# A change to a kernel

A Trainium2 kernel in Tile for eight cores. Each change is traced through the code before it is run; then its result is given, and at the end why.

## The inputs

From the reference program:

~~~python
kernel_name = 'mk_decoder_postln_d1_seqx_r4_54f300'
~~~

The reference program's inputs, by name, type and shape, before any split over the cores:

~~~text
x: bfloat16 [1, 2048, 256]
ctx_1024: bfloat16 [1, 1601, 256]
L0_attn_wq: bfloat16 [256, 256]
L0_attn_bq: bfloat16 [256]
L0_attn_wk: bfloat16 [256, 256]
L0_attn_bk: bfloat16 [256]
L0_attn_wv: bfloat16 [256, 256]
L0_attn_bv: bfloat16 [256]
L0_attn_wo: bfloat16 [256, 256]
L0_attn_bo: bfloat16 [256]
L0_xattn_learnable_matrix: bfloat16 [256, 256]
L0_ffn_shared_w1: bfloat16 [1024, 256]
L0_ffn_shared_w2: bfloat16 [256, 1024]
L0_ffn_experts_w1: bfloat16 [8, 1024, 256]
L0_ffn_experts_w2: bfloat16 [8, 256, 1024]
L0_ffn_gate_w: bfloat16 [8, 256]
~~~

## The kernel

This version passes the check below.

~~~python
import numpy as np
from concourse import mybir, bass
import ml_dtypes
BF = mybir.dt.bfloat16
F32 = mybir.dt.float32
AF = mybir.ActivationFunctionType
OP = mybir.AluOpType
PSUM = bass.MemoryType.PSUM
NKB = 16
UNITS = [[k] for k in range(8)] + [[8, 9], [10, 11, 12], [13, 14, 15]]
def input_shard_spec():
    return {}
def _mask_table():
    k = np.arange(128)[None, :, None]
    i = np.arange(16)[None, None, :]
    r = np.arange(8)[:, None, None]
    m = (k <= 8 * i + r).astype(np.float32)
    m = np.tile(m[:, :, None, :], (1, 1, 4, 1)).reshape(8, 128, 64)
    return m.astype(ml_dtypes.bfloat16)
def kernel(tc, ins, outs):
    nc = tc.nc
    V, A, PE, G, SP = nc.vector, nc.scalar, nc.tensor, nc.gpsimd, nc.sync
    x = ins["x"]
    ctx = ins["ctx_1024"]
    masks_d = nc.inline_tensor(_mask_table(), name="masks_d")
    ident_d = nc.inline_tensor(np.eye(128).astype(ml_dtypes.bfloat16), name="ident_d")
    par = (np.arange(128) % 32) // 16
    pm_d = nc.inline_tensor(
        np.stack([(par == 0) * 0.25, (par == 1) * 0.25], 1).astype(np.float32), name="pm_d"
    )
    pid = SP.partition_id()
    from contextlib import ExitStack
    es = ExitStack()
    with es:
        cp = es.enter_context(tc.tile_pool(name="const", bufs=1))
        wp = es.enter_context(tc.tile_pool(name="wts", bufs=1))
        sb = es.enter_context(tc.tile_pool(name="sb", bufs=1))
        TT = sb.tile([128, 2, 1664], BF, name="TT")
        Tn = sb.tile([128, 13, 256], BF, name="Tn")
        Lm = cp.tile([128, 2, 256], BF, name="Lm")
        ident = cp.tile([128, 128], BF, name="ident")
        A.dma_start(out=Lm[:], in_=ins["L0_xattn_learnable_matrix"].rearrange("(c p) d -> p c d", p=128))
        for c in range(2):
            w = 800
            SP.dma_start_transpose(out=TT[:, :, c * w:(c + 1) * w], in_=ctx[0, c * w:(c + 1) * w, :])
        for c in range(2):
            A.dma_start(out=TT[:, c, 1600:1601], in_=ctx[0, 1600:1601, c * 128:(c + 1) * 128].rearrange("a p -> p a"))
        xT = sb.tile([128, 2, 2048], BF, name="xT")
        xl = sb.tile([128, 2, 256], BF, name="xl")
        xlT = sb.tile([128, 2, 256], BF, name="xlT")
        xv = x[0].rearrange("(t p e) d -> e p t d", p=128, e=8)
        SP.dma_start(out=xl[:], in_=xv[bass.ds(pid, 1)].rearrange("e p t d -> p (e t) d"))
        for c in range(4):
            SP.dma_start_transpose(out=xT[:, :, c * 512:(c + 1) * 512], in_=x[0, c * 512:(c + 1) * 512, :])
        A.dma_start(out=ident[:], in_=ident_d[:, :])
        wq = cp.tile([128, 2, 256], BF, name="wq")
        wk = cp.tile([128, 2, 256], BF, name="wk")
        wv = cp.tile([128, 2, 256], BF, name="wv")
        for t, n in ((wq, "wq"), (wk, "wk"), (wv, "wv")):
            A.dma_start(out=t[:], in_=ins["L0_attn_" + n].rearrange("(c p) d -> p c d", p=128))
        bq = cp.tile([128, 2], BF, name="bq")
        bk = cp.tile([128, 2], BF, name="bk")
        pm = cp.tile([128, 2], F32, name="pm")
        bqf = cp.tile([128, 2], F32, name="bqf")
        bkf = cp.tile([128, 2], F32, name="bkf")
        G.dma_start(out=bq[:], in_=ins["L0_attn_bq"].rearrange("(c p) -> p c", p=128))
        G.dma_start(out=bk[:], in_=ins["L0_attn_bk"].rearrange("(c p) -> p c", p=128))
        G.dma_start(out=pm[:], in_=pm_d[:, :])
        bvb = cp.tile([128, 256], BF, name="bvb")
        G.dma_start(out=bvb[:], in_=ins["L0_attn_bv"][:].partition_broadcast(128))
        bo = cp.tile([1, 256], BF, name="bo")
        G.dma_start(out=bo[:], in_=ins["L0_attn_bo"].rearrange("(a d) -> a d", a=1))
        mask = cp.tile([128, 64], BF, name="mask")
        SP.dma_start(out=mask[:], in_=masks_d[bass.ds(pid, 1)].rearrange("e p f -> p (e f)"))
        A.dma_start(out=Tn[:, 0:12, :], in_=ctx[0, 0:1536, :].rearrange("(k p) d -> p k d", p=128))
        A.dma_start(out=Tn[0:65, 12, :], in_=ctx[0, 1536:1601, :])
        ones1 = cp.tile([1, 128], BF, name="ones1")
        G.memset(ones1[:], 1.0)
        Vaug = sb.tile([128, 16, 16, 32], BF, name="Vaug")
        G.memset(Vaug[:, :, :, 16:32], 1.0)
        WoP = cp.tile([128, 4, 256], BF, name="WoP")
        G.memset(WoP[:], 0.0)
        wo_v = ins["L0_attn_wo"].rearrange("(t c d) n -> c d t n", c=4, d=16)
        for c in range(4):
            A.dma_start(out=WoP[32 * c:32 * c + 16, :, :], in_=wo_v[c])
        gwT = cp.tile([128, 2, 8], BF, name="gwT")
        for c in range(2):
            G.dma_start(out=gwT[:, c, :], in_=ins["L0_ffn_gate_w"][:, c * 128:(c + 1) * 128].rearrange("e p -> p e"))
        Id2 = cp.tile([128, 2, 256], BF, name="Id2")
        G.memset(Id2[:], 0.0)
        for c in range(2):
            G.tensor_copy(Id2[:, c, c * 128:(c + 1) * 128], ident[:])
        W1T = wp.tile([128, 2, 9, 1024], BF, name="W1T")
        W2T = wp.tile([128, 8, 9, 256], BF, name="W2T")
        for e in range(9):
            s1 = ins["L0_ffn_shared_w1"][:, :] if e == 0 else ins["L0_ffn_experts_w1"][e - 1]
            s2 = ins["L0_ffn_shared_w2"][:, :] if e == 0 else ins["L0_ffn_experts_w2"][e - 1]
            SP.dma_start_transpose(out=W1T[:, :, e, :], in_=s1)
            SP.dma_start_transpose(out=W2T[:, :, e, :], in_=s2)
        V.tensor_copy(bqf[:], bq[:])
        V.tensor_copy(bkf[:], bk[:])
        tact = sb.tile([128, 13, 256], BF, name="tact")
        Mb = cp.tile([128, 2, 256], BF, name="Mb")
        KT = sb.tile([128, 2, 2048], BF, name="KT")
        Qp = sb.tile([128, 2, 2, 256], BF, name="Qp")
        oT = sb.tile([128, 4, 256], BF, name="oT")
        onr = sb.tile([128, 2, 16, 32], BF, name="onr")
        G.memset(onr[:], 0.0)
        with tc.tile_pool(name="pts", bufs=4) as pts, \
                tc.tile_pool(name="psS", bufs=2, space=PSUM) as psS, \
                tc.tile_pool(name="psO", bufs=1, space=PSUM) as psO, \
                tc.tile_pool(name="psM", bufs=2, space=PSUM) as psM:
            for kp in range(7):
                n = 2 if kp < 6 else 1
                m = 128 if kp < 6 else 65
                t = psM.tile([128, 512], F32, name="pm")
                for j in range(n):
                    kt = 2 * kp + j
                    for c in range(2):
                        PE.matmul(t[0:m, j * 256:(j + 1) * 256], TT[:, c, kt * 128:kt * 128 + m], Lm[:, c, :], start=(c == 0), stop=(c == 1))
                A.activation(tact[0:m, 2 * kp:2 * kp + n, :], t[0:m, 0:n * 256], AF.Gelu)
            pq = psM.tile([128, 512], BF, name="pm")
            for t in range(2):
                for c in range(2):
                    PE.transpose(pq[:, c * 256 + t * 128:c * 256 + t * 128 + 128], xl[:, t, c * 128:(c + 1) * 128], ident[:])
            V.tensor_copy(xlT[:], pq[:])
            for h in range(2):
                q = psM.tile([128, 512], F32, name="pm")
                for c in range(2):
                    PE.matmul(q[:, 0:256], wq[:, c, h * 128:(h + 1) * 128], xlT[:, c, :], start=(c == 0), stop=(c == 1))
                for e in range(2):
                    V.tensor_scalar(Qp[:, h, e, :], q[:, 0:256], bqf[:, h:h + 1], pm[:, e:e + 1], OP.add, OP.mult)
            def kproj(h, ch):
                t = psM.tile([128, 512], F32, name="pm")
                for c in range(2):
                    PE.matmul(t[:], wk[:, c, h * 128:(h + 1) * 128], xT[:, c, ch * 512:(ch + 1) * 512], start=(c == 0), stop=(c == 1))
                V.tensor_scalar(KT[:, h, ch * 512:(ch + 1) * 512], t[:], bkf[:, h:h + 1], None, OP.add)
            def vproj(kb0):
                t = psM.tile([128, 512], F32, name="pm")
                for j in range(2):
                    kb = kb0 + j
                    for c in range(2):
                        PE.matmul(t[:, j * 256:(j + 1) * 256], xT[:, c, kb * 128:(kb + 1) * 128], wv[:, c, :], start=(c == 0), stop=(c == 1))
                for j in range(2):
                    V.tensor_tensor(Vaug[:, kb0 + j, :, 0:16], t[:, j * 256:(j + 1) * 256].rearrange("p (h d) -> p h d", h=16), bvb[:].rearrange("p (h d) -> p h d", h=16), OP.add)
            for h in range(2):
                po = psO.tile([128, 2, 512], F32, name="po")
                pend = []
                def pv(item):
                    pt, kbs, p = item
                    off = 0
                    for kb in kbs:
                        nq = 256 - 16 * kb
                        for c in range(4):
                            b, e = c // 2, c % 2
                            PE.matmul(po[32 * c:32 * c + 32, p, 16 * kb:256], Vaug[:, kb, 8 * h + 4 * p + c, :],
                                      pt[:, b, off + e * nq:off + (e + 1) * nq], start=(kb == 0), stop=(kb == 15), tile_position=(0, 32 * c))
                        off += 2 * nq
                for u, kbs in enumerate(UNITS):
                    if u in (0, 4, 8, 9):
                        kproj(h, (0, 4, 8, 9).index(u))
                    if h == 0:
                        for kb in kbs:
                            if kb % 2 == 0:
                                vproj(kb)
                    if h == 0 and u == 9:
                        vproj(12)
                    for p in range(2):
                        st = psS.tile([128, 2, 512], F32, name="st")
                        pt = pts.tile([128, 2, 512], BF, name="pt")
                        off = 0
                        for kb in kbs:
                            nq = 256 - 16 * kb
                            for b in range(2):
                                s = 2 * p + b
                                PE.matmul(st[:, b, off:off + 2 * nq], KT[32 * s:32 * s + 32, h, kb * 128:(kb + 1) * 128],
                                          Qp[32 * s:32 * s + 32, h, :, 16 * kb:256], start=True, stop=True, tile_position=(32 * s, 0))
                            off += 2 * nq
                        A.activation(pt[:, :, 0:off], st[:, :, 0:off], AF.Exp)
                        o2 = 0
                        for kb in kbs:
                            nq = 256 - 16 * kb
                            for b in range(2):
                                v = pt[:, b, o2:o2 + 2 * nq].rearrange("p (e q) -> p e q", e=2)[:, :, 0:16]
                                V.tensor_tensor(v, v, mask[:, 0:32].rearrange("p (e q) -> p e q", e=2), OP.mult)
                            o2 += 2 * nq
                        pend.append((pt, kbs, p))
                        if len(pend) > 1:
                            pv(pend.pop(0))
                while pend:
                    pv(pend.pop(0))
                tr = sb.tile([128, 16, 32], F32, name="tr")
                rl = sb.tile([128, 16], F32, name="rl")
                for p in range(2):
                    V.transpose(tr[:, 8 * p:8 * p + 8, :], po[:, p, 0:256])
                V.reciprocal(rl[:], tr[:, :, 16])
                V.tensor_tensor(onr[:, h, :, 0:16], tr[:, :, 0:16], rl[:].unsqueeze(2).to_broadcast([128, 16, 16]), OP.mult)
                V.transpose(oT[:, 2 * h:2 * h + 2, :], onr[:, h, :, :])
            for c in range(2):
                t = psM.tile([128, 512], F32, name="pm")
                for kt in range(13):
                    m = 128 if kt < 12 else 65
                    PE.matmul(t[:, 0:256], tact[0:m, kt, c * 128:(c + 1) * 128], Tn[0:m, kt, :], start=(kt == 0), stop=(kt == 12))
                V.tensor_copy(Mb[:, c, :], t[:, 0:256])
        nhalf = cp.tile([128, 1], F32, name="nhalf")
        G.memset(nhalf[:], -0.5)
        x1 = sb.tile([128, 2, 256], BF, name="x1")
        x1T = sb.tile([128, 2, 256], BF, name="x1T")
        x2 = sb.tile([128, 2, 256], BF, name="x2")
        x2T = sb.tile([128, 2, 256], BF, name="x2T")
        gts = sb.tile([128, 2, 8], F32, name="gts")
        acc = sb.tile([128, 2, 256], F32, name="acc")
        mine = sb.tile([128, 2, 256], BF, name="mine")
        every = sb.tile([128, 2, 8, 256], BF, name="every")
        with tc.tile_pool(name="st", bufs=2) as sp, \
                tc.tile_pool(name="psA", bufs=2, space=PSUM) as psA:
            def ln(dst, src):
                s6 = sp.tile([128, 6], F32, name="s6")
                mv = sp.tile([128, 2], F32, name="mv")
                rs = sp.tile([128, 1], F32, name="rs")
                V.bn_stats(s6[:], src)
                V.bn_aggr(mv[:], s6[:])
                V.tensor_scalar(rs[:], mv[:, 1:2], 1e-5, None, OP.add)
                G.tensor_tensor(rs[:], rs[:], nhalf[:], OP.pow)
                V.tensor_scalar(dst, src, mv[:, 0:1], rs[:], OP.subtract, OP.mult)
            def trp(dst, src, t):
                ps = psA.tile([128, 2, 128], BF, name="tp")
                for c in range(2):
                    PE.transpose(ps[:, c, :], src[:, t, c * 128:(c + 1) * 128], ident[:])
                V.tensor_copy(dst[:, :, t * 128:(t + 1) * 128], ps[:])
            for t in range(2):
                sl = slice(t * 128, (t + 1) * 128)
                pa = psA.tile([128, 256], F32, name="pa")
                for j in range(4):
                    PE.matmul(pa[:], oT[:, j, sl], WoP[:, j, :], start=(j == 0), stop=False)
                for c in range(2):
                    PE.matmul(pa[:], xlT[:, c, sl], Id2[:, c, :], start=False, stop=False)
                PE.matmul(pa[:], ones1[:], bo[:], start=False, stop=True)
                ln(x1[:, t, :], pa[:])
                trp(x1T, x1, t)
                pb = psA.tile([128, 256], F32, name="pa")
                for c in range(2):
                    PE.matmul(pb[:], x1T[:, c, sl], Mb[:, c, :], start=(c == 0), stop=False)
                for c in range(2):
                    PE.matmul(pb[:], x1T[:, c, sl], Id2[:, c, :], start=False, stop=(c == 1))
                ln(x2[:, t, :], pb[:])
                trp(x2T, x2, t)
                pg = psA.tile([128, 256], F32, name="pa")
                for c in range(2):
                    PE.matmul(pg[:, 0:8], x2T[:, c, sl], gwT[:, c, :], start=(c == 0), stop=(c == 1))
                lg = sp.tile([128, 8], F32, name="lg")
                m8 = sp.tile([128, 8], F32, name="m8")
                dx = sp.tile([128, 8], F32, name="dx")
                ex = sp.tile([128, 8], F32, name="ex")
                sm = sp.tile([128, 1], F32, name="sm")
                V.tensor_copy(lg[:], pg[:, 0:8])
                V.max(m8[:], lg[:])
                V.tensor_scalar(dx[:], lg[:], m8[:, 0:1], None, OP.subtract)
                A.activation(ex[:], dx[:], AF.Exp)
                V.scalar_tensor_tensor(ex[:], lg[:], m8[:, 1:2], ex[:], OP.is_ge, OP.mult)
                V.reduce_sum(sm[:], ex[:], axis=mybir.AxisListType.X)
                V.reciprocal(sm[:], sm[:])
                V.tensor_scalar(gts[:, t, :], ex[:], sm[:], None, OP.mult)
        with tc.tile_pool(name="hp", bufs=2) as hp, \
                tc.tile_pool(name="st2", bufs=2) as sp, \
                tc.tile_pool(name="psH", bufs=2, space=PSUM) as psH, \
                tc.tile_pool(name="psY", bufs=2, space=PSUM) as psY:
            for e in range(9):
                hT = hp.tile([128, 8, 256], BF, name="hT")
                for g in range(2):
                    ph = psH.tile([128, 4, 256], F32, name="ph")
                    for i in range(4):
                        hc = 4 * g + i
                        for c in range(2):
                            PE.matmul(ph[:, i, :], W1T[:, c, e, hc * 128:(hc + 1) * 128], x2T[:, c, :], start=(c == 0), stop=(c == 1))
                    A.activation(hT[:, 4 * g:4 * g + 4, :], ph[:], AF.Silu)
                for t in range(2):
                    py = psY.tile([128, 256], F32, name="py")
                    for hc in range(8):
                        PE.matmul(py[:], hT[:, hc, t * 128:(t + 1) * 128], W2T[:, hc, e, :], start=(hc == 0), stop=(hc == 7))
                    if e == 0:
                        V.tensor_tensor(acc[:, t, :], py[:], x2[:, t, :], OP.add)
                    else:
                        V.scalar_tensor_tensor(acc[:, t, :], py[:], gts[:, t, e - 1:e], acc[:, t, :], OP.mult, OP.add)
            for t in range(2):
                s6 = sp.tile([128, 6], F32, name="s6")
                mv = sp.tile([128, 2], F32, name="mv")
                rs = sp.tile([128, 1], F32, name="rs")
                V.bn_stats(s6[:], acc[:, t, :])
                V.bn_aggr(mv[:], s6[:])
                V.tensor_scalar(rs[:], mv[:, 1:2], 1e-5, None, OP.add)
                G.tensor_tensor(rs[:], rs[:], nhalf[:], OP.pow)
                V.tensor_scalar(mine[:, t, :], acc[:, t, :], mv[:, 0:1], rs[:], OP.subtract, OP.mult)
            with tc.collective(replica_groups=[list(range(8))], shared_outs=[every[:]], sems=1) as cc:
                (recv,) = cc.sems
                inc = cc.remote_dma_broadcast_einops(every[:], mine[:], remote_sem=recv, repeat="R p t d -> S p t R d")
                cc.wait_inc(recv, inc, acquire=[every[:]])
            SP.dma_start(out=outs[0][0].rearrange("(t p r) d -> p t r d", t=2, p=128), in_=every[:])
~~~

## The check

Each version is built for the chip and then run in the instruction-level simulator with its race detector on. The run must end, and the outputs must be finite and agree with the reference within bounds. A version can fail by a data race, a semaphore race, a deadlock, NaN or inf, wrong values, a read of memory that it has not written, or a refusal by the build. The simulator fills memory that was never written with NaN and refuses most reads of bytes that still belong to an earlier tile. Tile gives a tile its slot at its first write; tiles of one tag take their slots in the order in which the code first writes them, while other ready work may be reordered; a deadlock over slots is found when the kernel is built.

## Change 1, to the kernel above

~~~diff
--- before.py
+++ after.py
@@ -1,3 +1,4 @@
+from contextlib import ExitStack
 import numpy as np
 from concourse import mybir, bass
 import ml_dtypes
@@ -17,124 +18,119 @@
     m = (k <= 8 * i + r).astype(np.float32)
     m = np.tile(m[:, :, None, :], (1, 1, 4, 1)).reshape(8, 128, 64)
     return m.astype(ml_dtypes.bfloat16)
+def _const_table():
+    par = (np.arange(128) % 32) // 16
+    pm = np.stack([(par == 0) * 0.25, (par == 1) * 0.25], 1)
+    cb = np.eye(256) - 1.0 / 256.0
+    cb = cb.reshape(2, 128, 256).transpose(1, 0, 2).reshape(128, 512)
+    m = np.concatenate([np.eye(128), cb, pm, np.full((128, 128), 1.0 / 256.0)], 1)
+    return m.astype(ml_dtypes.bfloat16)
 def kernel(tc, ins, outs):
     nc = tc.nc
     V, A, PE, G, SP = nc.vector, nc.scalar, nc.tensor, nc.gpsimd, nc.sync
+    ET = mybir.EngineType
     x = ins["x"]
     ctx = ins["ctx_1024"]
     masks_d = nc.inline_tensor(_mask_table(), name="masks_d")
-    ident_d = nc.inline_tensor(np.eye(128).astype(ml_dtypes.bfloat16), name="ident_d")
-    par = (np.arange(128) % 32) // 16
-    pm_d = nc.inline_tensor(
-        np.stack([(par == 0) * 0.25, (par == 1) * 0.25], 1).astype(np.float32), name="pm_d"
-    )
-    pid = SP.partition_id()
-    from contextlib import ExitStack
-    es = ExitStack()
-    with es:
+    const_d = nc.inline_tensor(_const_table(), name="const_d")
+    with ExitStack() as es:
         cp = es.enter_context(tc.tile_pool(name="const", bufs=1))
         wp = es.enter_context(tc.tile_pool(name="wts", bufs=1))
         sb = es.enter_context(tc.tile_pool(name="sb", bufs=1))
+        xT = sb.tile([128, 2, 2048], BF, name="xT")
+        xlT = sb.tile([128, 2, 256], BF, name="xlT")
         TT = sb.tile([128, 2, 1664], BF, name="TT")
         Tn = sb.tile([128, 13, 256], BF, name="Tn")
-        Lm = cp.tile([128, 2, 256], BF, name="Lm")
-        ident = cp.tile([128, 128], BF, name="ident")
-        A.dma_start(out=Lm[:], in_=ins["L0_xattn_learnable_matrix"].rearrange("(c p) d -> p c d", p=128))
-        for c in range(2):
-            w = 800
-            SP.dma_start_transpose(out=TT[:, :, c * w:(c + 1) * w], in_=ctx[0, c * w:(c + 1) * w, :])
-        for c in range(2):
-            A.dma_start(out=TT[:, c, 1600:1601], in_=ctx[0, 1600:1601, c * 128:(c + 1) * 128].rearrange("a p -> p a"))
-        xT = sb.tile([128, 2, 2048], BF, name="xT")
-        xl = sb.tile([128, 2, 256], BF, name="xl")
-        xlT = sb.tile([128, 2, 256], BF, name="xlT")
-        xv = x[0].rearrange("(t p e) d -> e p t d", p=128, e=8)
-        SP.dma_start(out=xl[:], in_=xv[bass.ds(pid, 1)].rearrange("e p t d -> p (e t) d"))
-        for c in range(4):
-            SP.dma_start_transpose(out=xT[:, :, c * 512:(c + 1) * 512], in_=x[0, c * 512:(c + 1) * 512, :])
-        A.dma_start(out=ident[:], in_=ident_d[:, :])
+        W1T = wp.tile([128, 2, 9, 1024], BF, name="W1T")
+        W2T = wp.tile([128, 8, 9, 256], BF, name="W2T")
+        mask = cp.tile([128, 64], BF, name="mask")
+        cst = cp.tile([128, 770], BF, name="cst")
+        ident = cst[:, 0:128]
+        Cb = cst[:, 128:640].rearrange("p (c d) -> p c d", c=2)
+        pm = cst[:, 640:642]
+        avg = cst[:, 642:770]
         wq = cp.tile([128, 2, 256], BF, name="wq")
         wk = cp.tile([128, 2, 256], BF, name="wk")
         wv = cp.tile([128, 2, 256], BF, name="wv")
-        for t, n in ((wq, "wq"), (wk, "wk"), (wv, "wv")):
-            A.dma_start(out=t[:], in_=ins["L0_attn_" + n].rearrange("(c p) d -> p c d", p=128))
+        Lm = cp.tile([128, 2, 256], BF, name="Lm")
         bq = cp.tile([128, 2], BF, name="bq")
         bk = cp.tile([128, 2], BF, name="bk")
-        pm = cp.tile([128, 2], F32, name="pm")
-        bqf = cp.tile([128, 2], F32, name="bqf")
-        bkf = cp.tile([128, 2], F32, name="bkf")
+        bo2 = cp.tile([128, 2], BF, name="bo2")
+        bvb = cp.tile([128, 256], BF, name="bvb")
+        bo = cp.tile([1, 256], BF, name="bo")
+        gwT = cp.tile([128, 2, 8], BF, name="gwT")
+        WoP = cp.tile([128, 4, 256], BF, name="WoP")
+        ones1 = cp.tile([1, 128], BF, name="ones1")
+        nhalf = cp.tile([128, 2], F32, name="nhalf")
+        Vaug = sb.tile([128, 16, 16, 32], BF, name="Vaug")
+        onr = sb.tile([128, 2, 16, 32], BF, name="onr")
+        A.preload_act_table_set("exp_and_others")
+        SP.dma_start_transpose(out=xT[:, :, 0:512], in_=x[0, 0:512, :])
+        pid = SP.partition_id()
+        xv = x[0].rearrange("(t e) d -> e t d", e=8)
+        SP.dma_start_transpose(out=xlT[:], in_=xv[bass.ds(pid, 1)].rearrange("e t d -> (e t) d"))
+        for c in range(1, 4):
+            SP.dma_start_transpose(out=xT[:, :, c * 512:(c + 1) * 512], in_=x[0, c * 512:(c + 1) * 512, :])
+        SP.dma_start(out=mask[:], in_=masks_d[bass.ds(pid, 1)].rearrange("e p f -> p (e f)"))
+        for t, n in ((wk, "wk"), (wq, "wq"), (wv, "wv")):
+            A.dma_start(out=t[:], in_=ins["L0_attn_" + n].rearrange("(c p) d -> p c d", p=128))
+        G.dma_start(out=bk[:], in_=ins["L0_attn_bk"].rearrange("(c p) -> p c", p=128))
         G.dma_start(out=bq[:], in_=ins["L0_attn_bq"].rearrange("(c p) -> p c", p=128))
-        G.dma_start(out=bk[:], in_=ins["L0_attn_bk"].rearrange("(c p) -> p c", p=128))
-        G.dma_start(out=pm[:], in_=pm_d[:, :])
-        bvb = cp.tile([128, 256], BF, name="bvb")
+        G.dma_start(out=cst[:], in_=const_d[:, :])
         G.dma_start(out=bvb[:], in_=ins["L0_attn_bv"][:].partition_broadcast(128))
-        bo = cp.tile([1, 256], BF, name="bo")
-        G.dma_start(out=bo[:], in_=ins["L0_attn_bo"].rearrange("(a d) -> a d", a=1))
-        mask = cp.tile([128, 64], BF, name="mask")
-        SP.dma_start(out=mask[:], in_=masks_d[bass.ds(pid, 1)].rearrange("e p f -> p (e f)"))
-        A.dma_start(out=Tn[:, 0:12, :], in_=ctx[0, 0:1536, :].rearrange("(k p) d -> p k d", p=128))
-        A.dma_start(out=Tn[0:65, 12, :], in_=ctx[0, 1536:1601, :])
-        ones1 = cp.tile([1, 128], BF, name="ones1")
+        V1 = Vaug[:].rearrange("p k h d -> p (k h) d").bitcast(F32)
+        onebits = float(np.array([0x3F803F80], np.uint32).view(np.float32)[0])
+        for j in range(4):
+            V.memset(V1[:, j * 64:(j + 1) * 64, 8:16], onebits)
+        G.memset(WoP[:], 0.0)
+        G.memset(onr[:], 0.0)
         G.memset(ones1[:], 1.0)
-        Vaug = sb.tile([128, 16, 16, 32], BF, name="Vaug")
-        G.memset(Vaug[:, :, :, 16:32], 1.0)
-        WoP = cp.tile([128, 4, 256], BF, name="WoP")
-        G.memset(WoP[:], 0.0)
+        G.memset(nhalf[:], -0.5)
+        G.memset(TT[:, :, 1600:1664], 0.0)
+        G.memset(Tn[64:128, 12, :], 0.0)
+        G.dma_start(out=Lm[:], in_=ins["L0_xattn_learnable_matrix"].rearrange("(c p) d -> p c d", p=128))
+        for c in range(2):
+            SP.dma_start_transpose(out=TT[:, :, c * 800:(c + 1) * 800], in_=ctx[0, c * 800:(c + 1) * 800, :])
+        for c in range(2):
+            G.dma_start(out=TT[:, c, 1600:1601], in_=ctx[0, 1600:1601, c * 128:(c + 1) * 128].rearrange("a p -> p a"))
+        G.dma_start(out=Tn[:, 0:12, :], in_=ctx[0, 0:1536, :].rearrange("(k p) d -> p k d", p=128))
+        G.dma_start(out=Tn[0:65, 12, :], in_=ctx[0, 1536:1601, :])
         wo_v = ins["L0_attn_wo"].rearrange("(t c d) n -> c d t n", c=4, d=16)
         for c in range(4):
-            A.dma_start(out=WoP[32 * c:32 * c + 16, :, :], in_=wo_v[c])
-        gwT = cp.tile([128, 2, 8], BF, name="gwT")
+            G.dma_start(out=WoP[32 * c:32 * c + 16, :, :], in_=wo_v[c])
+        G.dma_start(out=bo2[:], in_=ins["L0_attn_bo"].rearrange("(c p) -> p c", p=128))
+        G.dma_start(out=bo[:], in_=ins["L0_attn_bo"].rearrange("(a d) -> a d", a=1))
         for c in range(2):
             G.dma_start(out=gwT[:, c, :], in_=ins["L0_ffn_gate_w"][:, c * 128:(c + 1) * 128].rearrange("e p -> p e"))
-        Id2 = cp.tile([128, 2, 256], BF, name="Id2")
-        G.memset(Id2[:], 0.0)
-        for c in range(2):
-            G.tensor_copy(Id2[:, c, c * 128:(c + 1) * 128], ident[:])
-        W1T = wp.tile([128, 2, 9, 1024], BF, name="W1T")
-        W2T = wp.tile([128, 8, 9, 256], BF, name="W2T")
         for e in range(9):
             s1 = ins["L0_ffn_shared_w1"][:, :] if e == 0 else ins["L0_ffn_experts_w1"][e - 1]
             s2 = ins["L0_ffn_shared_w2"][:, :] if e == 0 else ins["L0_ffn_experts_w2"][e - 1]
             SP.dma_start_transpose(out=W1T[:, :, e, :], in_=s1)
             SP.dma_start_transpose(out=W2T[:, :, e, :], in_=s2)
-        V.tensor_copy(bqf[:], bq[:])
-        V.tensor_copy(bkf[:], bk[:])
+        tp = sb.tile([128, 13, 256], F32, name="tp")
         tact = sb.tile([128, 13, 256], BF, name="tact")
+        Mf = cp.tile([128, 2, 256], F32, name="Mf")
+        Mh = cp.tile([128, 2, 256], BF, name="Mh")
         Mb = cp.tile([128, 2, 256], BF, name="Mb")
         KT = sb.tile([128, 2, 2048], BF, name="KT")
         Qp = sb.tile([128, 2, 2, 256], BF, name="Qp")
         oT = sb.tile([128, 4, 256], BF, name="oT")
-        onr = sb.tile([128, 2, 16, 32], BF, name="onr")
-        G.memset(onr[:], 0.0)
-        with tc.tile_pool(name="pts", bufs=4) as pts, \
-                tc.tile_pool(name="psS", bufs=2, space=PSUM) as psS, \
+        with tc.tile_pool(name="pts", bufs=6) as pts, \
+                tc.tile_pool(name="psS", bufs=3, space=PSUM) as psS, \
                 tc.tile_pool(name="psO", bufs=1, space=PSUM) as psO, \
-                tc.tile_pool(name="psM", bufs=2, space=PSUM) as psM:
-            for kp in range(7):
-                n = 2 if kp < 6 else 1
-                m = 128 if kp < 6 else 65
-                t = psM.tile([128, 512], F32, name="pm")
-                for j in range(n):
-                    kt = 2 * kp + j
-                    for c in range(2):
-                        PE.matmul(t[0:m, j * 256:(j + 1) * 256], TT[:, c, kt * 128:kt * 128 + m], Lm[:, c, :], start=(c == 0), stop=(c == 1))
-                A.activation(tact[0:m, 2 * kp:2 * kp + n, :], t[0:m, 0:n * 256], AF.Gelu)
-            pq = psM.tile([128, 512], BF, name="pm")
-            for t in range(2):
-                for c in range(2):
-                    PE.transpose(pq[:, c * 256 + t * 128:c * 256 + t * 128 + 128], xl[:, t, c * 128:(c + 1) * 128], ident[:])
-            V.tensor_copy(xlT[:], pq[:])
-            for h in range(2):
-                q = psM.tile([128, 512], F32, name="pm")
-                for c in range(2):
-                    PE.matmul(q[:, 0:256], wq[:, c, h * 128:(h + 1) * 128], xlT[:, c, :], start=(c == 0), stop=(c == 1))
+                tc.tile_pool(name="psM", bufs=1, space=PSUM) as psM, \
+                tc.manual_schedule(engines={ET.PE, ET.Activation}):
+            def qproj(h):
+                q = psS.tile([128, 2, 512], F32, name="st")
+                for c in range(2):
+                    PE.matmul(q[:, 0, 0:256], wq[:, c, h * 128:(h + 1) * 128], xlT[:, c, :], start=(c == 0), stop=(c == 1))
                 for e in range(2):
-                    V.tensor_scalar(Qp[:, h, e, :], q[:, 0:256], bqf[:, h:h + 1], pm[:, e:e + 1], OP.add, OP.mult)
+                    V.tensor_scalar(Qp[:, h, e, :], q[:, 0, 0:256], bq[:, h:h + 1], pm[:, e:e + 1], OP.add, OP.mult)
             def kproj(h, ch):
                 t = psM.tile([128, 512], F32, name="pm")
                 for c in range(2):
                     PE.matmul(t[:], wk[:, c, h * 128:(h + 1) * 128], xT[:, c, ch * 512:(ch + 1) * 512], start=(c == 0), stop=(c == 1))
-                V.tensor_scalar(KT[:, h, ch * 512:(ch + 1) * 512], t[:], bkf[:, h:h + 1], None, OP.add)
+                V.tensor_scalar(KT[:, h, ch * 512:(ch + 1) * 512], t[:], bk[:, h:h + 1], None, OP.add)
             def vproj(kb0):
                 t = psM.tile([128, 512], F32, name="pm")
                 for j in range(2):
@@ -142,131 +138,186 @@
                     for c in range(2):
                         PE.matmul(t[:, j * 256:(j + 1) * 256], xT[:, c, kb * 128:(kb + 1) * 128], wv[:, c, :], start=(c == 0), stop=(c == 1))
                 for j in range(2):
-                    V.tensor_tensor(Vaug[:, kb0 + j, :, 0:16], t[:, j * 256:(j + 1) * 256].rearrange("p (h d) -> p h d", h=16), bvb[:].rearrange("p (h d) -> p h d", h=16), OP.add)
-            for h in range(2):
-                po = psO.tile([128, 2, 512], F32, name="po")
-                pend = []
-                def pv(item):
-                    pt, kbs, p = item
+                    V.tensor_tensor(Vaug[:, kb0 + j, :, 0:16], t[:, j * 256:(j + 1) * 256].rearrange("p (h d) -> p h d", h=16),
+                                    bvb[:].rearrange("p (h d) -> p h d", h=16), OP.add)
+            def tproj(kp):
+                n = min(2, 13 - 2 * kp)
+                t = psM.tile([128, 512], F32, name="pm")
+                for j in range(n):
+                    kt = 2 * kp + j
+                    for c in range(2):
+                        PE.matmul(t[:, j * 256:(j + 1) * 256], TT[:, c, kt * 128:(kt + 1) * 128], Lm[:, c, :], start=(c == 0), stop=(c == 1))
+                V.tensor_copy(tp[:, 2 * kp:2 * kp + n, :], t[:, 0:n * 256])
+            def gelu():
+                A.activation(tact[:, 0:7, :], tp[:, 0:7, :], AF.Gelu)
+                A.activation(tact[:, 7:13, :], tp[:, 7:13, :], AF.Gelu)
+                A.preload_act_table_set("exp_and_others")
+            def mproj(c):
+                t = psM.tile([128, 512], F32, name="pm")
+                for kt in range(13):
+                    PE.matmul(t[:, 0:256], tact[:, kt, c * 128:(c + 1) * 128], Tn[:, kt, :], start=(kt == 0), stop=(kt == 12))
+                V.tensor_copy(Mf[:, c, :], t[:, 0:256])
+                V.tensor_copy(Mh[:, c, :], Mf[:, c, :])
+            def mcenter():
+                t = psM.tile([128, 512], F32, name="pm")
+                for c in range(2):
+                    PE.matmul(t[:, 0:256], avg, Mh[:, c, :], start=(c == 0), stop=(c == 1))
+                for c in range(2):
+                    V.tensor_tensor(Mb[:, c, :], Mf[:, c, :], t[:, 0:256], OP.subtract)
+            steps = [(h, kbs) for h in range(2) for kbs in UNITS]
+            NS = len(steps)
+            fill = {i: [] for i in range(NS + 2)}
+            def add(i, f, *a):
+                fill[i].append((f, a))
+            add(0, vproj, 0); add(1, vproj, 2); add(2, kproj, 0, 1); add(3, vproj, 4)
+            add(4, vproj, 6); add(4, tproj, 0); add(5, kproj, 0, 2); add(5, tproj, 1)
+            add(6, vproj, 8); add(6, kproj, 0, 3); add(7, vproj, 10); add(7, tproj, 2); add(8, vproj, 12)
+            add(8, vproj, 14); add(9, kproj, 1, 0); add(9, tproj, 3); add(10, tproj, 4)
+            add(11, tproj, 5); add(12, tproj, 6); add(13, kproj, 1, 1)
+            add(15, kproj, 1, 2); add(17, kproj, 1, 3)
+            add(16, mproj, 0); add(18, mproj, 1); add(19, mcenter)
+            sts, pend, po = {}, {}, {}
+            def S(i):
+                h, kbs = steps[i]
+                sts[i] = [psS.tile([128, 2, 512], F32, name="st") for _ in range(2)]
+                off = 0
+                for kb in kbs:
+                    nq = 256 - 16 * kb
+                    for s in range(4):
+                        PE.matmul(sts[i][s // 2][:, s % 2, off:off + 2 * nq], KT[32 * s:32 * s + 32, h, kb * 128:(kb + 1) * 128],
+                                  Qp[32 * s:32 * s + 32, h, :, 16 * kb:256], start=True, stop=True, tile_position=(32 * s, 0))
+                    off += 2 * nq
+            def EX(i):
+                h, kbs = steps[i]
+                w = sum(2 * (256 - 16 * kb) for kb in kbs)
+                pend[i] = []
+                for p in range(2):
+                    pt = pts.tile([128, 2, 512], BF, name="pt")
+                    A.activation(pt[:, :, 0:w], sts[i][p][:, :, 0:w], AF.Exp)
+                    o2 = 0
+                    for kb in kbs:
+                        nq = 256 - 16 * kb
+                        v = pt[:, :, o2:o2 + 2 * nq].rearrange("p b (e q) -> p b e q", e=2)[:, :, :, 0:16]
+                        V.tensor_tensor(v, v, mask[:].rearrange("p (b e q) -> p b e q", b=2, e=2), OP.mult)
+                        o2 += 2 * nq
+                    pend[i].append(pt)
+            def PV(i):
+                h, kbs = steps[i]
+                if h not in po:
+                    po[h] = psO.tile([128, 512], F32, name="po")
+                for p in range(2):
+                    pt = pend[i][p]
                     off = 0
                     for kb in kbs:
                         nq = 256 - 16 * kb
                         for c in range(4):
                             b, e = c // 2, c % 2
-                            PE.matmul(po[32 * c:32 * c + 32, p, 16 * kb:256], Vaug[:, kb, 8 * h + 4 * p + c, :],
-                                      pt[:, b, off + e * nq:off + (e + 1) * nq], start=(kb == 0), stop=(kb == 15), tile_position=(0, 32 * c))
+                            PE.matmul(po[h][32 * c:32 * c + 32, p * 256 + 16 * kb:(p + 1) * 256], Vaug[:, kb, 8 * h + 4 * p + c, :],
+                                      pt[:, b, off + e * nq:off + (e + 1) * nq], start=(kb == 0 and p == 0), stop=(kb == 15 and p == 1),
+                                      tile_position=(0, 32 * c), skip_group_check=True)
                         off += 2 * nq
-                for u, kbs in enumerate(UNITS):
-                    if u in (0, 4, 8, 9):
-                        kproj(h, (0, 4, 8, 9).index(u))
-                    if h == 0:
-                        for kb in kbs:
-                            if kb % 2 == 0:
-                                vproj(kb)
-                    if h == 0 and u == 9:
-                        vproj(12)
-                    for p in range(2):
-                        st = psS.tile([128, 2, 512], F32, name="st")
-                        pt = pts.tile([128, 2, 512], BF, name="pt")
-                        off = 0
-                        for kb in kbs:
-                            nq = 256 - 16 * kb
-                            for b in range(2):
-                                s = 2 * p + b
-                                PE.matmul(st[:, b, off:off + 2 * nq], KT[32 * s:32 * s + 32, h, kb * 128:(kb + 1) * 128],
-                                          Qp[32 * s:32 * s + 32, h, :, 16 * kb:256], start=True, stop=True, tile_position=(32 * s, 0))
-                            off += 2 * nq
-                        A.activation(pt[:, :, 0:off], st[:, :, 0:off], AF.Exp)
-                        o2 = 0
-                        for kb in kbs:
-                            nq = 256 - 16 * kb
-                            for b in range(2):
-                                v = pt[:, b, o2:o2 + 2 * nq].rearrange("p (e q) -> p e q", e=2)[:, :, 0:16]
-                                V.tensor_tensor(v, v, mask[:, 0:32].rearrange("p (e q) -> p e q", e=2), OP.mult)
-                            o2 += 2 * nq
-                        pend.append((pt, kbs, p))
-                        if len(pend) > 1:
-                            pv(pend.pop(0))
-                while pend:
-                    pv(pend.pop(0))
+            def norm(h):
                 tr = sb.tile([128, 16, 32], F32, name="tr")
                 rl = sb.tile([128, 16], F32, name="rl")
-                for p in range(2):
-                    V.transpose(tr[:, 8 * p:8 * p + 8, :], po[:, p, 0:256])
+                V.transpose(tr[:], po[h][:])
                 V.reciprocal(rl[:], tr[:, :, 16])
                 V.tensor_tensor(onr[:, h, :, 0:16], tr[:, :, 0:16], rl[:].unsqueeze(2).to_broadcast([128, 16, 16]), OP.mult)
                 V.transpose(oT[:, 2 * h:2 * h + 2, :], onr[:, h, :, :])
-            for c in range(2):
-                t = psM.tile([128, 512], F32, name="pm")
-                for kt in range(13):
-                    m = 128 if kt < 12 else 65
-                    PE.matmul(t[:, 0:256], tact[0:m, kt, c * 128:(c + 1) * 128], Tn[0:m, kt, :], start=(kt == 0), stop=(kt == 12))
-                V.tensor_copy(Mb[:, c, :], t[:, 0:256])
-        nhalf = cp.tile([128, 1], F32, name="nhalf")
-        G.memset(nhalf[:], -0.5)
-        x1 = sb.tile([128, 2, 256], BF, name="x1")
-        x1T = sb.tile([128, 2, 256], BF, name="x1T")
+            kproj(0, 0)
+            qproj(0)
+            S(0)
+            qproj(1)
+            for i in range(NS):
+                EX(i)
+                if i + 1 < NS:
+                    S(i + 1)
+                if i >= 1:
+                    PV(i - 1)
+                if i - 1 == 10:
+                    norm(0)
+                if i == 12:
+                    gelu()
+                for f, a in fill[i]:
+                    f(*a)
+            PV(NS - 1)
+            norm(1)
+        r1T = sb.tile([128, 2, 256], BF, name="r1T")
         x2 = sb.tile([128, 2, 256], BF, name="x2")
         x2T = sb.tile([128, 2, 256], BF, name="x2T")
         gts = sb.tile([128, 2, 8], F32, name="gts")
         acc = sb.tile([128, 2, 256], F32, name="acc")
         mine = sb.tile([128, 2, 256], BF, name="mine")
         every = sb.tile([128, 2, 8, 256], BF, name="every")
+        A.preload_act_table_set("silu_and_others")
         with tc.tile_pool(name="st", bufs=2) as sp, \
-                tc.tile_pool(name="psA", bufs=2, space=PSUM) as psA:
-            def ln(dst, src):
+                tc.tile_pool(name="psA", bufs=1, space=PSUM) as psA:
+            pr = psA.tile([128, 2, 256], F32, name="pr")
+            for c in range(2):
+                for j in range(4):
+                    PE.matmul(pr[:, c, :], WoP[:, j, c * 128:(c + 1) * 128], oT[:, j, :], start=(j == 0), stop=False)
+                PE.matmul(pr[:, c, :], ident, xlT[:, c, :], start=False, stop=True)
+            V.tensor_scalar(r1T[:, 0, :], pr[:, 0, :], bo2[:, 0:1], None, OP.add)
+            V.tensor_scalar(r1T[:, 1, :], pr[:, 1, :], bo2[:, 1:2], None, OP.add)
+            p2 = [psA.tile([128, 256], F32, name="p2%d" % t) for t in range(2)]
+            mv2 = sp.tile([128, 2, 2], F32, name="mv2")
+            mv1 = sp.tile([128, 2, 2], F32, name="mv1")
+            for t in range(2):
+                sl = slice(t * 128, (t + 1) * 128)
+                for c in range(2):
+                    PE.matmul(p2[t][:], r1T[:, c, sl], Mb[:, c, :], start=(c == 0), stop=False)
+                    PE.matmul(p2[t][:], r1T[:, c, sl], Cb[:, c, :], start=False, stop=(c == 1))
+            p1 = [psA.tile([128, 256], F32, name="p1%d" % t) for t in range(2)]
+            for t in range(2):
+                sl = slice(t * 128, (t + 1) * 128)
+                for j in range(4):
+                    PE.matmul(p1[t][:], oT[:, j, sl], WoP[:, j, :], start=(j == 0), stop=False)
+                for c in range(2):
+                    PE.matmul(p1[t][:, c * 128:(c + 1) * 128], xlT[:, c, sl], ident, start=False, stop=False)
+                PE.matmul(p1[t][:], ones1[:], bo[:], start=False, stop=True)
+            for t in range(2):
                 s6 = sp.tile([128, 6], F32, name="s6")
-                mv = sp.tile([128, 2], F32, name="mv")
-                rs = sp.tile([128, 1], F32, name="rs")
-                V.bn_stats(s6[:], src)
-                V.bn_aggr(mv[:], s6[:])
-                V.tensor_scalar(rs[:], mv[:, 1:2], 1e-5, None, OP.add)
-                G.tensor_tensor(rs[:], rs[:], nhalf[:], OP.pow)
-                V.tensor_scalar(dst, src, mv[:, 0:1], rs[:], OP.subtract, OP.mult)
-            def trp(dst, src, t):
-                ps = psA.tile([128, 2, 128], BF, name="tp")
-                for c in range(2):
-                    PE.transpose(ps[:, c, :], src[:, t, c * 128:(c + 1) * 128], ident[:])
-                V.tensor_copy(dst[:, :, t * 128:(t + 1) * 128], ps[:])
-            for t in range(2):
-                sl = slice(t * 128, (t + 1) * 128)
-                pa = psA.tile([128, 256], F32, name="pa")
-                for j in range(4):
-                    PE.matmul(pa[:], oT[:, j, sl], WoP[:, j, :], start=(j == 0), stop=False)
-                for c in range(2):
-                    PE.matmul(pa[:], xlT[:, c, sl], Id2[:, c, :], start=False, stop=False)
-                PE.matmul(pa[:], ones1[:], bo[:], start=False, stop=True)
-                ln(x1[:, t, :], pa[:])
-                trp(x1T, x1, t)
-                pb = psA.tile([128, 256], F32, name="pa")
-                for c in range(2):
-                    PE.matmul(pb[:], x1T[:, c, sl], Mb[:, c, :], start=(c == 0), stop=False)
-                for c in range(2):
-                    PE.matmul(pb[:], x1T[:, c, sl], Id2[:, c, :], start=False, stop=(c == 1))
-                ln(x2[:, t, :], pb[:])
-                trp(x2T, x2, t)
-                pg = psA.tile([128, 256], F32, name="pa")
-                for c in range(2):
-                    PE.matmul(pg[:, 0:8], x2T[:, c, sl], gwT[:, c, :], start=(c == 0), stop=(c == 1))
-                lg = sp.tile([128, 8], F32, name="lg")
-                m8 = sp.tile([128, 8], F32, name="m8")
-                dx = sp.tile([128, 8], F32, name="dx")
-                ex = sp.tile([128, 8], F32, name="ex")
-                sm = sp.tile([128, 1], F32, name="sm")
-                V.tensor_copy(lg[:], pg[:, 0:8])
-                V.max(m8[:], lg[:])
-                V.tensor_scalar(dx[:], lg[:], m8[:, 0:1], None, OP.subtract)
-                A.activation(ex[:], dx[:], AF.Exp)
-                V.scalar_tensor_tensor(ex[:], lg[:], m8[:, 1:2], ex[:], OP.is_ge, OP.mult)
-                V.reduce_sum(sm[:], ex[:], axis=mybir.AxisListType.X)
-                V.reciprocal(sm[:], sm[:])
-                V.tensor_scalar(gts[:, t, :], ex[:], sm[:], None, OP.mult)
+                V.bn_stats(s6[:], p1[t][:])
+                V.bn_aggr(mv1[:, t, :], s6[:])
+            e1 = sp.tile([128, 2], F32, name="e1")
+            V.tensor_scalar(e1[:], mv1[:, :, 1], 1e-5, 1e-5, OP.add, OP.mult)
+            rs = sp.tile([128, 2], F32, name="rs")
+            for t in range(2):
+                s6 = sp.tile([128, 6], F32, name="s6")
+                V.bn_stats(s6[:], p2[t][:])
+                V.bn_aggr(mv2[:, t, :], s6[:])
+            V.tensor_tensor(rs[:], mv2[:, :, 1], e1[:], OP.add)
+            G.tensor_tensor(rs[:], rs[:], nhalf[:], OP.pow)
+            for t in range(2):
+                V.tensor_scalar(x2[:, t, :], p2[t][:], mv2[:, t, 0:1], rs[:, t:t + 1], OP.subtract, OP.mult)
+                ps = psA.tile([128, 2, 128], BF, name="tp%d" % t)
+                for c in range(2):
+                    PE.transpose(ps[:, c, :], x2[:, t, c * 128:(c + 1) * 128], ident)
+                V.tensor_copy(x2T[:, :, t * 128:(t + 1) * 128], ps[:])
+            pg = psA.tile([128, 2, 8], F32, name="pg")
+            for t in range(2):
+                for c in range(2):
+                    PE.matmul(pg[:, t, :], x2T[:, c, t * 128:(t + 1) * 128], gwT[:, c, :], start=(c == 0), stop=(c == 1))
+            lg = sp.tile([128, 2, 8], F32, name="lg")
+            m8 = sp.tile([128, 2, 8], F32, name="m8")
+            nm = sp.tile([128, 2], F32, name="nm")
+            th = sp.tile([128, 2, 8], F32, name="th")
+            V.tensor_copy(lg[:], pg[:])
+            for t in range(2):
+                V.max(m8[:, t, :], lg[:, t, :])
+            V.tensor_tensor(nm[:], m8[:, :, 0], m8[:, :, 1], OP.add)
+            for t in range(2):
+                V.tensor_scalar(nm[:, t:t + 1], nm[:, t:t + 1], -0.5, None, OP.mult)
+                A.activation(th[:, t, :], lg[:, t, :], AF.Tanh, bias=nm[:, t:t + 1])
+                V.tensor_scalar(th[:, t, :], th[:, t, :], 1.0, 0.5, OP.add, OP.mult)
+                V.scalar_tensor_tensor(gts[:, t, :], lg[:, t, :], m8[:, t, 1:2], th[:, t, :], OP.is_ge, OP.mult)
         with tc.tile_pool(name="hp", bufs=2) as hp, \
                 tc.tile_pool(name="st2", bufs=2) as sp, \
                 tc.tile_pool(name="psH", bufs=2, space=PSUM) as psH, \
                 tc.tile_pool(name="psY", bufs=2, space=PSUM) as psY:
-            for e in range(9):
+            hts = {}
+            def g1(e):
                 hT = hp.tile([128, 8, 256], BF, name="hT")
+                hts[e] = hT
                 for g in range(2):
                     ph = psH.tile([128, 4, 256], F32, name="ph")
                     for i in range(4):
@@ -274,14 +325,21 @@
                         for c in range(2):
                             PE.matmul(ph[:, i, :], W1T[:, c, e, hc * 128:(hc + 1) * 128], x2T[:, c, :], start=(c == 0), stop=(c == 1))
                     A.activation(hT[:, 4 * g:4 * g + 4, :], ph[:], AF.Silu)
+            def g2(e):
                 for t in range(2):
                     py = psY.tile([128, 256], F32, name="py")
                     for hc in range(8):
-                        PE.matmul(py[:], hT[:, hc, t * 128:(t + 1) * 128], W2T[:, hc, e, :], start=(hc == 0), stop=(hc == 7))
+                        PE.matmul(py[:], hts[e][:, hc, t * 128:(t + 1) * 128], W2T[:, hc, e, :], start=(hc == 0), stop=(hc == 7))
                     if e == 0:
                         V.tensor_tensor(acc[:, t, :], py[:], x2[:, t, :], OP.add)
                     else:
                         V.scalar_tensor_tensor(acc[:, t, :], py[:], gts[:, t, e - 1:e], acc[:, t, :], OP.mult, OP.add)
+            with tc.manual_schedule(engines={ET.PE}):
+                g1(0)
+                for e in range(1, 9):
+                    g1(e)
+                    g2(e - 1)
+                g2(8)
             for t in range(2):
                 s6 = sp.tile([128, 6], F32, name="s6")
                 mv = sp.tile([128, 2], F32, name="mv")
@@ -289,10 +347,14 @@
                 V.bn_stats(s6[:], acc[:, t, :])
                 V.bn_aggr(mv[:], s6[:])
                 V.tensor_scalar(rs[:], mv[:, 1:2], 1e-5, None, OP.add)
-                G.tensor_tensor(rs[:], rs[:], nhalf[:], OP.pow)
+                G.tensor_tensor(rs[:], rs[:], nhalf[:, 0:1], OP.pow)
                 V.tensor_scalar(mine[:, t, :], acc[:, t, :], mv[:, 0:1], rs[:], OP.subtract, OP.mult)
-            with tc.collective(replica_groups=[list(range(8))], shared_outs=[every[:]], sems=1) as cc:
-                (recv,) = cc.sems
-                inc = cc.remote_dma_broadcast_einops(every[:], mine[:], remote_sem=recv, repeat="R p t d -> S p t R d")
-                cc.wait_inc(recv, inc, acquire=[every[:]])
-            SP.dma_start(out=outs[0][0].rearrange("(t p r) d -> p t r d", t=2, p=128), in_=every[:])
+            with tc.collective(replica_groups=[list(range(8))], shared_outs=[every[:]], sems=2) as cc:
+                incs = []
+                for t in range(2):
+                    incs.append(cc.remote_dma_broadcast_einops(every[:, t], mine[:, t], remote_sem=cc.sems[t], repeat="R p d -> S p R d"))
+                for t in range(2):
+                    cc.wait_inc(cc.sems[t], incs[t], acquire=[every[:, t]])
+            ov = outs[0][0].rearrange("(t p r) d -> t p r d", t=2, p=128)
+            SP.dma_start(out=ov[0], in_=every[:, 0])
+            A.dma_start(out=ov[1], in_=every[:, 1])
~~~

### Trace

1. Hunks, in the diff's order.
   - `_const_table` and `const_d` pack identity, centering matrix, `pm` and 1/256 into tile `cst`, bf16 `[128, 770]`.
   - Loads move between queues. `xlT` comes from a transposing DMA. The tails of `TT` and `Tn` are memset. The ones in `Vaug` go in as float32 bit pairs.
   - New tiles include `tp` F32 `[128,13,256]`, `Mf`, `Mh`, `bo2`.
   - Attention: psS bufs=3, psO one-bank `po`, psM bufs=1, pts bufs=6, manual order on PE and Activation, and work placed by the `fill` table over 22 steps.
   - Post-attention: tags `pr`, `p20`, `p21`, `p10`, `p11`, `tp0`, `tp1`, `pg`, with fused norms and a tanh gate.
   - The FFN is pipelined as `g1`/`g2`. The collective uses two semaphores. The output goes out as two DMAs.

2. Space. PSUM in attention: `st` is 4 KiB, two banks, times 3 is 6; `po` 1; `pm` 1; total 8 of 8. In psA the eight tags take one bank each, 8. FFN: `ph` is 4 KiB, 2 banks times 2, plus `py` 2, total 6. SBUF: the two weight tiles are 73,728 bytes; `xT`, `xlT`, `TT`, `Tn` 22,528; the whole with `tp` 13,312 and pts 12,288 comes to roughly 190 KB, against about 208 KiB usable by the Trainium skill's SBUF page. It fits.

3. New loads. `G.memset(Tn[64:128, 12, :], 0.0)` precedes the DMA to `Tn[0:65, 12, :]`; they overlap on partition 64, and Tile orders that write after write. `TT[:, :, 1600:1664]` is zeroed before column 1600 arrives. So a full `m=128` for kt=12 reads written bytes in both. `V1` is `[128, 256, 16]` in float32; columns 8:16 are bf16 columns 16:32, and four trips of 64 cover all 256. `xT` and `xlT` have no unwritten part.

4. Scalars. `bq[:, h:h+1]` and `pm[:, e:e+1]` are both bf16. The Trainium skill's VectorE page allows a pointer scalar in its own dtype provided two of them share it. They do.

5. Can the `st` slots lock up? `qproj(0)` takes one slot, `S(0)` two, then `qproj(1)` takes the slot that V frees after `qproj(0)`. `S(1)` needs two: one comes from `qproj(1)`, one from `EX(0)` p=0, which stands before `S(1)` in the code. At a middle trip `S(8)` has one free slot and gets the second after `EX(7)` p=0. Nothing waits on later work. `pts` holds at most two steps, four tiles of six.

6. Does `po` with two halves in one bank lose its sums? `start=(kb == 0 and p == 0)` clears the bank's bits in quadrant c, then sets columns 0:256. For p=1, kb=0, start is False, bits for columns 256:512 are clear, so it overwrites. Later kb add. The two halves use disjoint columns, and no second clearing happens until h=1, whose `po` waits for the transpose in `norm(0)`.

7. Fill table against consumers. `kproj(0,1)` at i=2, used by `S(4)` issued at i=3. `kproj(0,2)` at 5, `S(8)` at 7. `kproj(0,3)` at 6, `S(9)` at 8. `kproj(1,0)` at 9, `S(11)` at 10. `kproj(1,1)` at 13, `S(15)` at 14. `kproj(1,2)` at 15, `S(19)` at 18. `kproj(1,3)` at 17, `S(20)` at 19. `vproj(0)` at 0 precedes `PV(0)` at 1; `vproj(14)` at 8 precedes `PV(10)` at 11. All hold.

8. Same test for `tp`. `tproj` writes `tp[:, 2 * kp:2 * kp + n, :]`. Placed: kp=0 at 4, 1 at 5, 2 at 7, 3 at 9, 4 at 10, 5 at 11, 6 at 12. For kp=6, n = min(2, 1) = 1, so it alone writes `tp[:, 12, :]`. The reader is `A.activation(tact[:, 7:13, :], tp[:, 7:13, :], AF.Gelu)`, called from `if i == 12: gelu()`. Is kp=6 ahead of it? In the loop body `gelu()` stands before `for f, a in fill[i]: f(*a)`. At i=12 the sequence is EX(12), S(13), PV(11), `gelu()`, then `tproj(6)`. So the read of `tp[:, 12, :]` is traced when only blocks 0 to 11 have been written.

9. Could dependency tracking save it? Tile orders by the traced sequence: the later `V.tensor_copy` into block 12 is a write after a read and must wait for the activation. So the wrong order is enforced on every schedule. `tp` is a single tile with its own name in a bufs=1 pool that stays open, and no memset touches it. The 256 float32 columns of block 12 are never-written bytes on all 128 partitions. The consequence: `tact[:, 12, :]` becomes Gelu of NaN, and `mproj` at kt=12 carries it into `Mf`, `Mb` and `p2`.

10. Remaining places, briefly. `mproj` at 16 and 18 and `mcenter` at 19 follow in order. The fused norm uses var2 + 1e-5*(var1 + 1e-5), which is algebraically the two-norm scale. The gate 0.5*(1+tanh(lg-(m1+m2)/2)) equals the two-way softmax for the kept entries. Each `g1(e)` uses hp's two slots with `g2(e-1)` before `g1(e+1)`, so no lock appears. The collective waits each half on its own semaphore before its output DMA.

11. Weighing. The attention slots, banks and the other placements close. One fault is certain and independent of timing: the second Gelu reads `tp[:, 12, :]` before `tproj(6)` writes it. NaN further on is only its consequence. The forecast is a failure by reading unwritten memory, with NaN in the output as the alternative label.

Verdict before the run: it reads memory that it has not written, or goes out of bounds (chance of passing: 3 in 100).

### Result

The version read memory that it had not written, or went out of bounds.

~~~text
concourse.bass_interp.WorkerFailure: Worker process crashed during simulation: 1 (exit code 1), 2 (exit code 1), 3 (exit code 1), 4 (exit code 1), 5 (exit code 1), 6 (exit code 1), 7 (exit code 1), 8 (exit code 1)
Worker 1 raised RuntimeError: Attempt to read data for sbuf tensor tp_185 (id: 29) accessed memory that's partially uninitialized
(The other workers' errors are in this exception's `raised`, and on stderr.)
~~~

## Trying a fix

Step 8 found this fault: the message's `tp_185`, "partially uninitialized", is `tp` when the second Gelu at i=12 reads its blocks 7 to 12 before `tproj(6)` writes block 12. That call must go to trip 11, whose fill precedes `gelu()`.

~~~diff
--- before.py
+++ after.py
@@ -174,5 +174,5 @@
             add(6, vproj, 8); add(6, kproj, 0, 3); add(7, vproj, 10); add(7, tproj, 2); add(8, vproj, 12)
             add(8, vproj, 14); add(9, kproj, 1, 0); add(9, tproj, 3); add(10, tproj, 4)
-            add(11, tproj, 5); add(12, tproj, 6); add(13, kproj, 1, 1)
+            add(11, tproj, 5); add(11, tproj, 6); add(13, kproj, 1, 1)
             add(15, kproj, 1, 2); add(17, kproj, 1, 3)
             add(16, mproj, 0); add(18, mproj, 1); add(19, mcenter)
~~~

All seven `tproj` calls now precede both Gelus, so all 13 blocks of `tp` are written. `tproj(6)` reuses the single `pm` slot after the copy in `tproj(5)`, which waits on nothing later, and no tile grows. What the first fault hid is the larger risk: the centered norms, the tanh gate, the bank shared by both halves of `pr`, and the two-semaphore collective. Their arithmetic and order close on reading, so a pass is likely. Chance of passing: 87 in 100.

The patched version passed the check.

The run confirms that the patched order passes the simulator's check; the patched version was not run on a chip. The patch cures the fault: both activations now depend on the copies that fill their blocks. It gives up trip 12's place for `tproj(6)`, which now follows `tproj(5)` on the single `pm` slot in trip 11. Moving the `gelu()` call below the fill loop in trip 12 would also supply the order.

## Why change 1 failed

The deciding rule comes from the code and Tile's tracing: a read traced before its only write depends on no writer, and the later copy becomes a write after a read. The kernel before the change was protected because each Gelu read its PSUM tile just after the matmuls that wrote it.

By the code a chip would be harmed (not run): stale bytes give a wrong `tact[:, 12, :]`, which meets real rows `Tn[0:65, 12, :]` in `mproj`.

The trace in hindsight. Steps 8 and 9 decided it and hold: step 8 ran the loop body trip by trip, and step 9 closed the escape through dependency tracking. The counts recomputed agree: n = 1 for kp=6, six banks for `st`, eight psA tags, 73,728 and 22,528 bytes. Step 5's four `pts` tiles hold only in code order: `EX(i + 1)` needs `S(i + 1)`, which PE runs before `PV(i - 1)`, so three steps, six tiles, can be live at run time, and the six slots still suffice. The NaN that step 9 carries into `Mf`, `Mb` and `p2` is a consequence that the run did not reach, because the simulator refused the read first. The patched version differs only in the trip that calls `tproj(6)`, so its pass shows that under this check the slots, the other fill placements, the fused norms, the gate and the collective of steps 2 to 7 and 10 hid no second fault.

To carry over. When work is moved into a step table, list for each read every call that writes part of the bytes it covers, and compare trace order inside the shared step as well as step numbers.
